# First full raw kernel: bit-faithful tanh recurrence over five engines, then top-4 routed FFN with fixed expert shares

A Trainium2 kernel in raw Bass, reviewed for correctness before it was run.

## The reference

~~~python
import numpy as np
import jax
import jax.numpy as jnp
def _softmax(x, axis=-1):
    return jax.nn.softmax(x, axis=axis)
def _gelu(x):
    return jax.nn.gelu(x, approximate=True)
def _silu(x):
    return jax.nn.silu(x)
def _sigmoid(x):
    return jax.nn.sigmoid(x)
def _layernorm(x, axis=-1, eps=1e-05):
    m = jnp.mean(x, axis=axis, keepdims=True)
    v = jnp.var(x, axis=axis, keepdims=True)
    return (x - m) / jnp.sqrt(v + eps)
def _scatter_add(tgt, idx, src, axis=0):
    return tgt.at[idx].add(src)
def _segment_sum(src, seg, n):
    return jax.ops.segment_sum(src, seg, n)
kernel_name = 'mk_adaln_ffn_d1_seqx_r4_ef16b6'
def setup_inputs(seed: int=0):
    np.random.seed(seed)
    _w = jnp.asarray
    def _rec_inputs():
        import jax
        import jax.numpy as jnp
        _rk = jax.random.key(seed)
        x = -7.109e-05 + 0.9999 * jax.random.normal(jax.random.fold_in(_rk, 1), (2, 1024, 256), jnp.float32)
        _lenS = 1024 - jax.random.randint(jax.random.fold_in(_rk, 7), (2,), 0, max(1, 1024 // 4) + 1, jnp.int32)
        _lenS2 = 1024 - jax.random.randint(jax.random.fold_in(_rk, 8), (2,), 0, max(1, 1024 // 4) + 1, jnp.int32)
        cond_1024 = -0.00356592 + 0.997978 * jax.random.normal(jax.random.fold_in(_rk, 11), (2, 256), jnp.float32)
        return (x, cond_1024)
    x, cond_1024 = _rec_inputs()
    def _L0_cond_setup():
        import jax, jax.numpy as jnp
        import numpy as np
        import math
        N, T, D, H = (128, 128, 256, 256)
        key = jax.random.key(seed)
        k1, k2, k3, k4 = jax.random.split(key, 4)
        x = jax.random.normal(k1, (N, T, D), dtype=jnp.float32)
        h0 = jax.random.normal(k2, (N, H), dtype=jnp.float32)
        Wx = jax.random.normal(k3, (D, H), dtype=jnp.float32) / math.sqrt(D)
        Wh = jax.random.normal(k4, (H, H), dtype=jnp.float32) / math.sqrt(H)
        b = jnp.zeros((H,), dtype=jnp.float32)
        return {'x': x, 'h0': h0, 'Wx': Wx, 'Wh': Wh, 'b': b}
    _L0_cond_all = _L0_cond_setup()
    _L0_cond_in = {k: v for k, v in _L0_cond_all.items() if k in ('Wx', 'Wh', 'b')}
    del _L0_cond_all
    def _L0_ffn_setup():
        import jax, jax.numpy as jnp
        import numpy as np
        TOP_K = 4
        key = jax.random.key(seed)
        ks = jax.random.split(key, 8)
        B, S, D, I, E = (4, 512, 256, 128, 16)
        scale = 0.05
        return {'x': jax.random.normal(ks[0], (B, S, D), dtype=jnp.float32), 'router_w': jax.random.normal(ks[1], (E, D), dtype=jnp.float32) * scale, 'w1_w': jax.random.normal(ks[2], (E, I, D), dtype=jnp.float32) * scale, 'w1_b': jax.random.normal(ks[3], (E, I), dtype=jnp.float32) * scale, 'w2_w': jax.random.normal(ks[4], (E, D, I), dtype=jnp.float32) * scale, 'w2_b': jax.random.normal(ks[5], (E, D), dtype=jnp.float32) * scale, 'w3_w': jax.random.normal(ks[6], (E, I, D), dtype=jnp.float32) * scale, 'w3_b': jax.random.normal(ks[7], (E, I), dtype=jnp.float32) * scale}
    _L0_ffn_all = _L0_ffn_setup()
    _L0_ffn_in = {k: v for k, v in _L0_ffn_all.items() if k in ('router_w', 'w1_w', 'w1_b', 'w2_w', 'w2_b', 'w3_w', 'w3_b')}
    del _L0_ffn_all
    return {'x': x, 'cond_1024': cond_1024, 'L0_cond_Wx': _L0_cond_in['Wx'], 'L0_cond_Wh': _L0_cond_in['Wh'], 'L0_cond_b': _L0_cond_in['b'], 'L0_ffn_router_w': _L0_ffn_in['router_w'], 'L0_ffn_w1_w': _L0_ffn_in['w1_w'], 'L0_ffn_w1_b': _L0_ffn_in['w1_b'], 'L0_ffn_w2_w': _L0_ffn_in['w2_w'], 'L0_ffn_w2_b': _L0_ffn_in['w2_b'], 'L0_ffn_w3_w': _L0_ffn_in['w3_w'], 'L0_ffn_w3_b': _L0_ffn_in['w3_b']}
def reference(x, cond_1024, L0_cond_Wx, L0_cond_Wh, L0_cond_b, L0_ffn_router_w, L0_ffn_w1_w, L0_ffn_w1_b, L0_ffn_w2_w, L0_ffn_w2_b, L0_ffn_w3_w, L0_ffn_w3_b):
    import jax
    import jax.numpy as jnp
    def _L0_cond_ref(x, h0, Wx, Wh, b):
        import jax, jax.numpy as jnp
        import numpy as np
        import math
        N, T, D, H = (128, 128, 256, 256)
        xw = jnp.einsum('ntd,dh->nth', x, Wx) + b
        def step(h_prev, xw_t):
            h_next = jnp.tanh(xw_t + h_prev @ Wh)
            return (h_next, h_next)
        _, hs = jax.lax.scan(step, h0, jnp.swapaxes(xw, 0, 1))
        return jnp.swapaxes(hs, 0, 1)
    def _L0_ffn_ref(x, router_w, w1_w, w1_b, w2_w, w2_b, w3_w, w3_b):
        import jax, jax.numpy as jnp
        import numpy as np
        TOP_K = 4
        B, S, D = x.shape
        E = router_w.shape[0]
        K = TOP_K
        scores = jax.nn.softmax(jnp.einsum('bsd,ed->bse', x, router_w), axis=-1)
        top_scores, sel = jax.lax.top_k(scores, K)
        sel_flat = sel.reshape(B, S * K)
        ts_flat = top_scores.reshape(B, S * K)
        idxs = jnp.argsort(sel_flat, axis=-1, stable=True)
        ts = jnp.take_along_axis(ts_flat, idxs, axis=-1)
        tok = idxs // K
        xs = jnp.take_along_axis(x, tok[:, :, None], axis=1)
        T = S * K // E
        xs = xs.reshape(B, E, T, D).transpose(1, 0, 2, 3).reshape(E, B * T, D)
        h1 = jnp.einsum('end,eid->eni', xs, w1_w) + w1_b[:, None, :]
        h3 = jnp.einsum('end,eid->eni', xs, w3_w) + w3_b[:, None, :]
        h = jax.nn.silu(h1) * h3
        out = jnp.einsum('eni,edi->end', h, w2_w) + w2_b[:, None, :]
        out = out.reshape(E, B, T, D).transpose(1, 0, 2, 3).reshape(B, S * K, D)
        out = out * ts[:, :, None]
        res = jax.vmap(lambda t, o: jnp.zeros((S, D), x.dtype).at[t].add(o))(tok, out)
        return res
    x = x + _L0_ffn_ref(_L0_cond_ref(x, cond_1024, L0_cond_Wx, L0_cond_Wh, L0_cond_b), L0_ffn_router_w, L0_ffn_w1_w, L0_ffn_w1_b, L0_ffn_w2_w, L0_ffn_w2_b, L0_ffn_w3_w, L0_ffn_w3_b)
    return x
_drawn_inputs = setup_inputs
def setup_inputs(seed=0):
    import zlib
    import numpy as np
    out = dict(_drawn_inputs(seed))
    spreads = {'L0_cond_b': (0.0, 0.533)}
    factors = {'cond_1024': 8.0,
     'L0_cond_Wh': 2.705,
     'L0_ffn_w1_w': 2.677,
     'L0_ffn_w1_b': 8.0,
     'L0_ffn_w2_b': 4.789,
     'L0_ffn_w3_b': 8.0}
    for name, (base, spread) in spreads.items():
        noise = np.random.default_rng([zlib.crc32(name.encode()), seed]).standard_normal(out[name].shape)
        drawn = base * np.exp(spread * noise) if base else spread * noise
        out[name] = jnp.asarray(drawn.astype(out[name].dtype))
    for name, factor in factors.items():
        out[name] = (out[name] * factor).astype(out[name].dtype)
    return out
~~~

## The kernel

A first version; none has passed the check yet.

The kernel reproduces the fp32 recurrence rounding for rounding, since its gain makes it sensitive to the last bit. Products are split Dekker-style, fused accumulation is rebuilt with round-to-odd sums and two corrective scans, and tanh is the rational approximation evaluated with ScalarE's fused scale-and-bias. The router, expert projections and weighted combination follow, with large buffers aliased to fit SBUF. Engines are ordered by explicit semaphores whose targets are computed from the trip number.

~~~python
from contextlib import ExitStack
import concourse.bass as bass
from concourse import mybir
P = 128
NB, T, D, E, I, K = 2, 1024, 256, 16, 128, 4
DC = D // P
GW = D // 4
BLK = 128
NBLK = T // BLK
BT = BLK * NB
NTOK = NB * T
TILES = NTOK // P
SHARE = T * K // E
SHARE_BITS = SHARE.bit_length() - 1
SMALLEST = 2.0 ** -126
SPLIT = 4097.0
CHAINS = DC * 2 * NB
COLS = DC * NB
NUDGE = 2.0 ** -24 * (1 + 2.0 ** -10)
TANH_NUM = (-2.76076847742355e-16, 2.00018790482477e-13, -8.60467152213735e-11, 5.12229709037114e-08,
            1.48572235717979e-05, 6.37261928875436e-04, 4.89352455891786e-03)
TANH_DEN = (1.19825839466702e-06, 1.18534705686654e-04, 2.26843463243900e-03, 4.89352518554385e-03)
TANH_BOUND = 7.99881172180175781
TANH_SMALL = 0.0004
ROW_LINKS, PRODUCT_LINKS, SUM_LINKS, TANH_LINKS = 38, 6, 28, 9
assert SHARE == 1 << SHARE_BITS
def program(nc, xT, x_tok, h0, WxT, WhT, b, rw, w1, w1_b, w2, w2_b, w3, w3_b, ident, tri, par, iota, out):
    f32, i32, u32 = mybir.dt.float32, mybir.dt.int32, mybir.dt.uint32
    ACT = mybir.ActivationFunctionType
    ALU = mybir.AluOpType
    AX = mybir.AxisListType
    with ExitStack() as ctx:
        def sbuf(name, shape, dt=f32):
            return ctx.enter_context(nc.sbuf_tensor(name, shape, dt))
        def psum(name):
            return ctx.enter_context(nc.psum_tensor(name, [P, 512], f32))
        def sem(name):
            return ctx.enter_context(nc.semaphore(name))
        identity = sbuf("identity", [P, P])
        router = sbuf("router", [P, DC, E])
        up = sbuf("up", [P, E, 2, DC, I])
        up_b = sbuf("up_b", [P, 2, E])
        down = sbuf("down", [P, E, D])
        down_b = sbuf("down_b", [E, D])
        earlier = sbuf("earlier", [P, P])
        same = sbuf("same", [P, P])
        expert_no = sbuf("expert_no", [P, E])
        consts = sbuf("consts", [P, len(TANH_NUM) + len(TANH_DEN)])
        ones = sbuf("ones", [P, P])
        one = sbuf("one", [P, 1])
        states = sbuf("states", [P, DC, NTOK])
        prev = sbuf("prev", [P, DC, BT])
        parts = sbuf("parts", [P, 3, COLS])
        small = sbuf("small", [P, 12, COLS])
        pre, clipped, sq, num, den, inv, neg_den, quot, rem, is_small, kept, rest_of = (small[:, i] for i in range(12))
        silu = sbuf("silu", [P, 2, BT])
        hidden = sbuf("hidden", [P, E, NTOK])
        logits = sbuf("logits", [P, TILES, E])
        probs = sbuf("probs", [P, TILES, E])
        stat = sbuf("stat", [P, 3, TILES])
        top = sbuf("top", [P, TILES, 8])
        top_i = sbuf("top_i", [P, TILES, 8], u32)
        top_f = sbuf("top_f", [P, TILES, 8])
        chosen = sbuf("chosen", [P, E, TILES])
        place = sbuf("place", [P, E, TILES])
        place_i = sbuf("place_i", [P, E, TILES], i32)
        dealt = sbuf("dealt", [P, K, TILES])
        comb = sbuf("comb", [P, TILES, E])
        comb_t = sbuf("comb_t", [P, 2, E])
        flat_hidden = hidden[:].rearrange("p e n -> p (e n)")
        taken = [0]
        def take(size):
            taken[0] += size
            assert taken[0] <= E * NTOK
            return flat_hidden[:, taken[0] - size:taken[0]]
        xw = take(DC * NTOK).rearrange("p (o n) -> p o n", o=DC)
        wx, wx_hi, wx_lo = (take(DC * D).rearrange("p (o k) -> p o k", o=DC) for _ in range(3))
        wh, wh_hi, wh_lo = (take(CHAINS * P).rearrange("p (o m) -> p o m", o=DC) for _ in range(3))
        bias = take(DC)
        first_scratch = taken[0]
        x_row = take(2 * NTOK).rearrange("p (s n) -> p s n", s=2)
        x_hi, x_lo, row_ph, row_pl, row_s, row_e, row_t, row_v = (take(NTOK) for _ in range(8))
        row_bit = take(NTOK).bitcast(i32)
        taken[0] = first_scratch
        diag = take(3 * COLS * P).rearrange("p (a j m) -> p a j m", a=3, j=COLS)
        pair_size = CHAINS * (P + 1) * 2
        sums = [take(pair_size) for _ in range(2)]
        drops = take(CHAINS * P * 2)
        ph, pl, s_, e_, t_, v_ = (take(CHAINS * P) for _ in range(6))
        bit = take(CHAINS * P).bitcast(i32)
        flat_states = states[:].rearrange("p c n -> p (c n)")
        is_k = flat_states[:, 0:K * E * TILES].rearrange("p (k e t) -> p k e t", k=K, e=E)
        work = flat_states[:, K * E * TILES:2 * K * E * TILES].rearrange("p (k e t) -> p k e t", k=K, e=E)
        comb_T = flat_states[0:E, K * E * TILES:K * E * TILES + 2 * P].rearrange("e (s n) -> e s n", s=2)
        ones_scan = flat_states[:, 2 * K * E * TILES:2 * K * E * TILES + E * TILES]
        up_flat = up[:].rearrange("p e w c i -> p (e w c i)")
        staged = up_flat[:, 0:2 * E * P].rearrange("p (s e n) -> p s e n", s=2, e=E)
        rest = up_flat[:, 2 * E * P:]
        acc = rest[:, 0:4 * D].rearrange("p (s a d) -> p s a d", s=2, a=2)
        x_res = rest[:, 4 * D:6 * D].rearrange("p (s d) -> p s d", s=2)
        result = rest[:, 6 * D:8 * D].rearrange("p (s d) -> p s d", s=2)
        comb_T_all = rest[0:E, 8 * D:8 * D + NTOK]
        spread = [psum("spread0"), psum("spread1"), psum("spread2")]
        h1_ps = [psum("h1_0"), psum("h1_1")]
        h3_ps = [psum("h3_0"), psum("h3_1")]
        lg_ps = psum("lg_ps")
        down_ps = [h1_ps[0], h3_ps[0], h1_ps[1], h3_ps[1]]
        earlier_ps, same_ps = spread[0][:, 0:E * TILES], spread[1][:, 0:E * TILES]
        combT_ps, b2_ps = [*spread, lg_ps], lg_ps[:, 0:D]
        TQ = TILES // len(combT_ps)
        BANKS = len(down_ps)
        PAIRS = E // 2
        rec_loaded, ffn_loaded, row_loaded = sem("rec_loaded"), sem("ffn_loaded"), [sem("row_loaded0"), sem("row_loaded1")]
        row_link, row_added = sem("row_link"), sem("row_added")
        product_link, sum_link, tanh_link, horner_link = sem("product_link"), sem("sum_link"), sem("tanh_link"), sem("horner_link")
        consts_ready, ones_set = sem("consts_ready"), sem("ones_set")
        parts_ready, spread_ready = sem("parts_ready"), sem("spread_ready")
        diag_ready = [sem("diag_ready0"), sem("diag_ready1"), sem("diag_ready2")]
        sq_ready, den_ready, num_ready = sem("sq_ready"), sem("den_ready"), sem("num_ready")
        quot_ready, tanh_ready, prev_ready = sem("quot_ready"), sem("tanh_ready"), sem("prev_ready")
        h1_made, h3_made, silu_made, hidden_made = sem("h1_made"), sem("h3_made"), sem("silu_made"), sem("hidden_made")
        lg_made, lg_copied = sem("lg_made"), sem("lg_copied")
        shifted, exp_made, chosen_ready, counted = sem("shifted"), sem("exp_made"), sem("chosen_ready"), sem("counted")
        dve_step, ones_ready, one_ready = sem("dve_step"), sem("ones_ready"), sem("one_ready")
        tile_staged, comb_staged, combT_made, combT_copied = sem("tile_staged"), sem("comb_staged"), sem("combT_made"), sem("combT_copied")
        b2_made, b2_added, down_made, down_used = sem("b2_made"), sem("b2_added"), sem("down_made"), sem("down_used")
        acc0_step = sem("acc0_step")
        xres_loaded = [sem("xres_loaded0"), sem("xres_loaded1")]
        tile_done, stored = sem("tile_done"), [sem("stored0"), sem("stored1")]
        REC_LOADS, FFN_LOADS = 13, 10
        FREE = 2
        LG_FREE = 1
        def waits(eng, s, value):
            if not isinstance(value, int) or value > 0:
                eng.wait_ge(s, value)
        def is_int(v):
            return isinstance(v, int)
        def tokens(blk):
            return slice(blk * BT, blk * BT + BT) if is_int(blk) else bass.ds(blk * BT, BT)
        block = ctx.enter_context(nc.Block())
        @block.sync
        def _(sp):
            for o in range(DC):
                rows = slice(o * P, o * P + P)
                sp.dma_start(wx[:, o], WxT[rows]).then_inc(rec_loaded, 16)
                for n in range(NB):
                    sp.dma_start(wh[:, o].rearrange("p (c n k) -> p c n k", c=DC, n=NB)[:, :, n],
                                 WhT[rows].rearrange("p (c k) -> p c k", c=DC)).then_inc(rec_loaded, 16)
                sp.dma_start(parts[:, 0, o * NB:o * NB + NB], h0[rows]).then_inc(rec_loaded, 16)
                sp.dma_start(bias[:, o:o + 1], b[rows]).then_inc(rec_loaded, 16)
            sp.dma_start(identity[:], ident).then_inc(rec_loaded, 16)
            sp.dma_start(earlier[:], tri).then_inc(rec_loaded, 16)
            sp.dma_start(same[:], par).then_inc(rec_loaded, 16)
            def load_row(k, slot):
                one_row = slice(k, k + 1) if is_int(k) else bass.ds(k, 1)
                sp.dma_start(x_row[:, slot], xT[one_row, :].to_broadcast([P, NTOK])).then_inc(row_loaded[slot], 16)
            for slot in range(2):
                load_row(slot, slot)
            sp.dma_start(router[:], rw.rearrange("(c p) n -> p c n", p=P)).then_inc(ffn_loaded, 16)
            for w, src in enumerate((w1, w3)):
                for c in range(DC):
                    sp.dma_start(up[:, :, w, c, :], src[c * P:c * P + P].rearrange("p (e i) -> p e i", e=E)).then_inc(ffn_loaded, 16)
            for w, src in enumerate((w1_b, w3_b)):
                sp.dma_start(up_b[:, w, :], src).then_inc(ffn_loaded, 16)
            sp.dma_start(down[:], w2.rearrange("i (e d) -> i e d", e=E)).then_inc(ffn_loaded, 16)
            sp.dma_start(down_b[:], w2_b).then_inc(ffn_loaded, 16)
            sp.dma_start(expert_no[:], iota).then_inc(ffn_loaded, 16)
            with sp.Fori(1, D // 2) as v:
                for slot in range(2):
                    sp.wait_ge(row_added, 2 * v - 1 + slot)
                    load_row(2 * v + slot, slot)
            sp.wait_ge(h3_made, NBLK * E)
            for slot in range(2):
                sp.dma_start(x_res[:, slot], x_tok[slot * P:slot * P + P]).then_inc(xres_loaded[slot], 16)
            def store(tile, slot):
                rows = slice(tile * P, tile * P + P) if is_int(tile) else bass.ds(tile * P, P)
                sp.wait_ge(tile_done, tile + 1)
                sp.dma_start(out[rows], result[:, slot]).then_inc(stored[slot], 16)
            with sp.Fori(0, TILES // 2 - 1) as v:
                for slot in range(2):
                    store(2 * v + slot, slot)
                    sp.wait_ge(stored[slot], 16 * (v + 1))
                    sp.dma_start(x_res[:, slot], x_tok[bass.ds((2 * v + 2 + slot) * P, P)]).then_inc(xres_loaded[slot], 16)
            for slot in range(2):
                store(TILES - 2 + slot, slot)
            for slot in range(2):
                sp.wait_ge(stored[slot], 16 * (TILES // 2))
        @block.tensor
        def _(pe):
            def spread_state(t):
                for a in range(3):
                    pe.wait_ge(diag_ready[a], t + 1)
                    nc.tensor.matmul(spread[a][:, 0:COLS * P], ones[:], diag[:, a].rearrange("p j m -> p (j m)"),
                                     start=True, stop=True).then_inc(spread_ready, 1)
            def up_part(blk, e, part):
                w, half, c = part // (2 * DC), part // DC % 2, part % DC
                cols = slice(half * P, half * P + P)
                ps, used, made = ((h1_ps, silu_made, h1_made), (h3_ps, hidden_made, h3_made))[w]
                if half == 0 and c == 0:
                    waits(pe, used, blk * E + e - 1 + FREE)
                mm = nc.tensor.matmul(ps[e % 2][:, cols], up[:, e, w, c, :], prev[:, c, cols], start=c == 0, stop=c == DC - 1)
                if half == 1 and c == DC - 1:
                    mm.then_inc(made, 1)
            def router_part(blk, j):
                if j == 0:
                    waits(pe, lg_copied, blk + LG_FREE)
                for c in range(DC):
                    mm = nc.tensor.matmul(lg_ps[:, j * E:j * E + E], prev[:, c, j * P:j * P + P], router[:, c, :],
                                          start=c == 0, stop=c == DC - 1)
                if j == 1:
                    mm.then_inc(lg_made, 1)
            pe.wait_ge(ones_set, 1)
            with pe.Fori(0, T) as t:
                spread_state(t)
            pe.wait_ge(ffn_loaded, 16 * FFN_LOADS)
            with pe.Fori(0, NBLK - 1) as blk:
                pe.wait_ge(prev_ready, blk + 1)
                for j in range(2):
                    router_part(blk, j)
                for e in range(E):
                    for part in range(4 * DC):
                        up_part(blk, e, part)
            pe.wait_ge(prev_ready, NBLK)
            for j in range(2):
                router_part(NBLK - 1, j)
            for e in range(E):
                for part in range(4 * DC):
                    up_part(NBLK - 1, e, part)
            pe.wait_ge(chosen_ready, 1)
            flat = chosen[:].rearrange("p e t -> p (e t)")
            nc.tensor.matmul(earlier_ps, earlier[:], flat, start=True, stop=True)
            nc.tensor.matmul(same_ps, same[:], flat, start=True, stop=True).then_inc(counted, 1)
            pe.wait_ge(down_used, BANKS)
            for tile in range(TILES):
                n = tile % TQ * P
                mm = nc.tensor.transpose(combT_ps[tile // TQ][0:E, n:n + P], comb[:, tile, :], identity[:])
                if tile % TQ == TQ - 1:
                    mm.then_inc(combT_made, 1)
            with pe.Fori(0, TILES // 2) as v:
                for slot in range(2):
                    tile = 2 * v + slot
                    pe.wait_ge(tile_staged, tile + 1)
                    for pair in range(PAIRS):
                        bank = down_ps[pair % BANKS]
                        pe.wait_ge(down_used, tile * PAIRS + pair + 1)
                        for q in range(2):
                            mm = nc.tensor.matmul(bank[:, q * D:q * D + D], staged[:, slot, 2 * pair + q, :],
                                                  down[:, 2 * pair + q, :], start=True, stop=True)
                        mm.then_inc(down_made, 1)
                        if pair == BANKS:
                            pe.wait_ge(comb_staged, tile + 1)
                            nc.tensor.matmul(b2_ps, comb_T[:, slot], down_b[:], start=True, stop=True).then_inc(b2_made, 1)
        @block.scalar
        def _(act):
            def silu_of(blk, e):
                waits(act, h1_made, blk * E + e + 1)
                waits(act, hidden_made, blk * E + e - 1 + FREE)
                nc.scalar.activation(silu[:, e % 2], h1_ps[e % 2][:, 0:BT], ACT.Silu, bias=up_b[:, 0, e:e + 1]).then_inc(silu_made, 1)
            def horner(out, coeff):
                for j in range(COLS):
                    ins = nc.scalar.activation(out[:, j:j + 1], sq[:, j:j + 1], ACT.Identity, scale=out[:, j:j + 1], bias=coeff)
                return ins
            NUM, DEN = len(TANH_NUM), len(TANH_DEN)
            def coeff(i):
                return consts[:, i:i + 1]
            act.wait_ge(rec_loaded, 16 * REC_LOADS)
            act.wait_ge(consts_ready, NUM + DEN)
            with act.Fori(0, T) as t:
                act.wait_ge(parts_ready, t + 1)
                for j in range(COLS):
                    ins = nc.scalar.activation(diag[:, 1, j], identity[:], ACT.Identity, scale=parts[:, 1, j:j + 1])
                ins.then_inc(diag_ready[1], 1)
                act.wait_ge(sq_ready, t + 1)
                nc.scalar.activation(num, sq, ACT.Identity, scale=TANH_NUM[0], bias=coeff(1))
                nc.scalar.activation(den, sq, ACT.Identity, scale=TANH_DEN[0], bias=coeff(NUM + 1)).then_inc(horner_link, 1)
                act.wait_ge(horner_link, t * (NUM - 2) + 1)
                horner(num, coeff(2))
                horner(den, coeff(NUM + 2)).then_inc(horner_link, 1)
                act.wait_ge(horner_link, t * (NUM - 2) + 2)
                horner(num, coeff(3)).then_inc(horner_link, 1)
                horner(den, coeff(NUM + 3)).then_inc(den_ready, 1)
                for i in range(4, NUM):
                    act.wait_ge(horner_link, t * (NUM - 2) + i - 1)
                    ins = horner(num, coeff(i))
                    ins.then_inc(num_ready if i == NUM - 1 else horner_link, 1)
                act.wait_ge(quot_ready, t + 1)
                for j in range(COLS):
                    ins = nc.scalar.activation(rem[:, j:j + 1], quot[:, j:j + 1], ACT.Identity, scale=neg_den[:, j:j + 1], bias=num[:, j:j + 1])
                ins.then_inc(horner_link, 1)
                act.wait_ge(horner_link, t * (NUM - 2) + NUM - 2)
                for j in range(COLS):
                    ins = nc.scalar.activation(quot[:, j:j + 1], rem[:, j:j + 1], ACT.Identity, scale=inv[:, j:j + 1], bias=quot[:, j:j + 1])
                ins.then_inc(tanh_ready, 1)
            act.wait_ge(ffn_loaded, 16 * FFN_LOADS)
            with act.Fori(0, NBLK - 1) as blk:
                nc.scalar.preload_act_table_set("silu_and_others")
                for e in range(E):
                    silu_of(blk, e)
            for e in range(E):
                silu_of(NBLK - 1, e)
                if e == 1:
                    act.wait_ge(shifted, 1)
                    nc.scalar.activation(probs[:], logits[:], ACT.Exp).then_inc(exp_made, 1)
            def stage_hidden(tile, slot):
                cols = slice(tile * P, tile * P + P) if is_int(tile) else bass.ds(tile * P, P)
                nc.scalar.copy(staged[:, slot], hidden[:, :, cols]).then_inc(tile_staged, 1)
            def stage_comb(tile, slot):
                cols = slice(tile * P, tile * P + P) if is_int(tile) else bass.ds(tile * P, P)
                one_tile = slice(tile, tile + 1) if is_int(tile) else bass.ds(tile, 1)
                nc.scalar.copy(comb_t[:, slot], comb[:, one_tile, :].rearrange("p t e -> p (t e)"))
                nc.scalar.copy(comb_T[:, slot], comb_T_all[:, cols]).then_inc(comb_staged, 1)
            act.wait_ge(h3_made, NBLK * E)
            act.wait_ge(hidden_made, NBLK * E + FREE)
            for slot in range(2):
                stage_hidden(slot, slot)
            for i, bank in enumerate(combT_ps):
                act.wait_ge(combT_made, i + 1)
                nc.scalar.copy(comb_T_all[:, i * TQ * P:(i + 1) * TQ * P], bank[0:E, :]).then_inc(combT_copied, 1)
            act.wait_ge(combT_copied, len(combT_ps))
            for slot in range(2):
                stage_comb(slot, slot)
            with act.Fori(1, TILES // 2) as v:
                for slot in range(2):
                    act.wait_ge(down_made, (2 * v + slot - 1) * PAIRS)
                    stage_hidden(2 * v + slot, slot)
                    act.wait_ge(tile_done, 2 * v + slot - 1)
                    stage_comb(2 * v + slot, slot)
        @block.gpsimd
        def _(pool):
            def copy(dst, src):
                ones = one[:]
                while len(ones.shape) < len(dst.shape):
                    ones = ones.unsqueeze(1)
                return nc.gpsimd.tensor_tensor(out=dst, in0=src, in1=ones.to_broadcast(list(dst.shape)), op=ALU.mult)
            for i, value in enumerate(TANH_NUM + TANH_DEN):
                nc.gpsimd.memset(consts[:, i:i + 1], value).then_inc(consts_ready, 1)
            nc.gpsimd.memset(ones[:], 1.0).then_inc(ones_set, 1)
            nc.gpsimd.memset(one[:], 1.0).then_inc(one_ready, 1)
            pool.wait_ge(one_ready, 1)
            pool.wait_ge(rec_loaded, 16 * REC_LOADS)
            with pool.Fori(0, T) as t:
                pool.wait_ge(parts_ready, t + 1)
                nc.gpsimd.tensor_tensor(out=diag[:, 2], in0=identity[:].unsqueeze(1).to_broadcast([P, COLS, P]),
                                        in1=parts[:, 2].unsqueeze(2).to_broadcast([P, COLS, P]), op=ALU.mult).then_inc(diag_ready[2], 1)
            pool.wait_ge(parts_ready, T + 1)
            copy(prev[:], states[:, :, tokens(0)]).then_inc(prev_ready, 1)
            with pool.Fori(1, NBLK) as blk:
                pool.wait_ge(h3_made, blk * E)
                pool.wait_ge(lg_made, blk)
                copy(prev[:], states[:, :, tokens(blk)]).then_inc(prev_ready, 1)
            pool.wait_ge(prev_ready, NBLK)
            nc.gpsimd.memset(ones_scan, 1.0).then_inc(ones_ready, 1)
        @block.vector
        def _(dve):
            done = [0]
            def link(ins):
                done[0] += 1
                ins.then_inc(dve_step, 1)
                dve.wait_ge(dve_step, done[0])
            def links(semaphore, first):
                count = [0]
                def linked(ins):
                    count[0] += 1
                    ins.then_inc(semaphore, 1)
                    dve.wait_ge(semaphore, first + count[0])
                return linked, count
            def tt(out, a, c, op):
                return nc.vector.tensor_tensor(out=out, in0=a, in1=c, op=op)
            def stt(out, a, scalar, c, op0, op1):
                return nc.vector.scalar_tensor_tensor(out=out, in0=a, scalar=scalar, in1=c, op0=op0, op1=op1)
            def halves(hi, lo, x, linked):
                linked(stt(lo, x, SPLIT, x, ALU.mult, ALU.subtract))
                linked(stt(hi, x, SPLIT, lo, ALU.mult, ALU.subtract))
                return tt(lo, x, hi, ALU.subtract)
            def add_product(r, lo, a, ph, pl, s, e, t, v, bit, odd, linked):
                linked(tt(s, a, ph, ALU.add))
                linked(tt(e, s, a, ALU.subtract))
                linked(tt(t, s, e, ALU.subtract))
                tt(t, a, t, ALU.subtract)
                linked(tt(e, ph, e, ALU.subtract))
                linked(tt(e, t, e, ALU.add))
                linked(tt(v, e, pl, ALU.add))
                if odd:
                    linked(tt(e, v, e, ALU.subtract))
                    nc.vector.tensor_single_scalar(out=bit, in_=v.bitcast(i32), scalar=1, op=ALU.bitwise_and)
                    linked(tt(e, pl, e, ALU.subtract))
                    nc.vector.tensor_scalar(out=t, in0=bit, scalar1=-NUDGE, scalar2=NUDGE, op0=ALU.mult, op1=ALU.add)
                    linked(stt(e, e, 2.0 ** 126, v, ALU.mult, ALU.mult))
                    linked(stt(e, e, 1.0, t, ALU.min, ALU.mult))
                    linked(stt(e, e, -NUDGE, v, ALU.max, ALU.mult))
                    linked(tt(v, v, e, ALU.add))
                last = tt(r, s, v, ALU.add)
                if lo is not None:
                    linked(last)
                    linked(tt(e, r, s, ALU.subtract))
                    last = tt(lo, v, e, ALU.subtract)
                return last
            def input_row(k, slot):
                linked, count = links(row_link, k * ROW_LINKS)
                col = bass.ds(k, 1)
                x = x_row[:, slot]
                linked(halves(x_hi, x_lo, x, linked))
                for o in range(DC):
                    w, hi, lo = wx[:, o, col], wx_hi[:, o, col], wx_lo[:, o, col]
                    linked(nc.vector.tensor_scalar(out=row_ph, in0=x, scalar1=w, scalar2=None, op0=ALU.mult))
                    linked(stt(row_pl, x_hi, hi, row_ph, ALU.mult, ALU.subtract))
                    linked(stt(row_pl, x_hi, lo, row_pl, ALU.mult, ALU.add))
                    linked(stt(row_pl, x_lo, hi, row_pl, ALU.mult, ALU.add))
                    linked(stt(row_pl, x_lo, lo, row_pl, ALU.mult, ALU.add))
                    last = add_product(xw[:, o], None, xw[:, o], row_ph, row_pl, row_s, row_e, row_t, row_v, row_bit, True, linked)
                    if o < DC - 1:
                        linked(last)
                last.then_inc(row_added, 1)
                dve.wait_ge(row_added, k + 1)
                assert count[0] == ROW_LINKS, count
            def by_chain(x):
                return x.rearrange("p (h k) -> p h k", h=CHAINS)
            def pairs(x):
                return x.rearrange("p (h k two) -> p h k two", h=CHAINS, two=2)
            def step(t):
                tt(diag[:, 0], identity[:].unsqueeze(1).to_broadcast([P, COLS, P]),
                   parts[:, 0].unsqueeze(2).to_broadcast([P, COLS, P]), ALU.mult).then_inc(diag_ready[0], 1)
                linked, count = links(product_link, t * PRODUCT_LINKS)
                shape = [P, DC, COLS * P]
                h, h_hi, h_lo = (spread[a][:, 0:COLS * P].unsqueeze(1).to_broadcast(shape) for a in range(3))
                by_o = [x.rearrange("p (o m) -> p o m", o=DC) for x in (ph, pl, s_, e_, t_)]
                dve.wait_ge(spread_ready, 3 * t + 1)
                tt(by_o[0], h, wh, ALU.mult)
                dve.wait_ge(spread_ready, 3 * t + 2)
                tt(by_o[1], h_hi, wh_hi, ALU.mult)
                linked(tt(by_o[2], h_hi, wh_lo, ALU.mult))
                linked(tt(pl, pl, ph, ALU.subtract))
                dve.wait_ge(spread_ready, 3 * t + 3)
                tt(by_o[3], h_lo, wh_hi, ALU.mult)
                linked(tt(pl, pl, s_, ALU.add))
                tt(by_o[4], h_lo, wh_lo, ALU.mult)
                linked(tt(pl, pl, e_, ALU.add))
                linked(tt(pl, pl, t_, ALU.add))
                for i in range(CHAINS):
                    ins = nc.vector.tensor_tensor_scan(out=pairs(sums[0])[:, i, 1:, 0], data0=by_chain(ph)[:, i], data1=by_chain(pl)[:, i],
                                                       initial=0.0, op0=ALU.add, op1=ALU.add)
                linked(ins)
                assert count[0] == PRODUCT_LINKS, count
                linked, count = links(sum_link, t * SUM_LINKS)
                for i, (guess, better) in enumerate(((sums[0], sums[1]), (sums[1], sums[0]))):
                    r, lo = pairs(guess)[:, :, 0:P, 1], pairs(drops)[:, :, :, 0]
                    linked(add_product(r, lo, pairs(guess)[:, :, 0:P, 0], *(by_chain(x) for x in (ph, pl, s_, e_, t_, v_, bit)),
                                       odd=i == 1, linked=linked))
                    for j in range(CHAINS):
                        at = j * (P + 1) * 2
                        ins = nc.vector.tensor_tensor_scan(out=better[:, at + 1:at + 1 + 2 * P], data0=guess[:, at:at + 2 * P],
                                                           data1=drops[:, j * 2 * P:(j + 1) * 2 * P], initial=0.0,
                                                           op0=ALU.subtract, op1=ALU.subtract)
                    linked(ins)
                halves_of = pairs(sums[0])[:, :, P, 0].rearrange("p (o c n) -> p o c n", o=DC, c=DC)
                now = bass.ds(t * NB, NB)
                by_batch = [x.rearrange("p (o n) -> p o n", o=DC) for x in (pre, parts[:, 0])]
                linked(tt(by_batch[0], halves_of[:, :, 0], halves_of[:, :, 1], ALU.add))
                linked(tt(by_batch[0], xw[:, :, now], by_batch[0], ALU.add))
                assert count[0] == SUM_LINKS, count
                linked, count = links(tanh_link, t * TANH_LINKS)
                linked(nc.vector.tensor_scalar(out=clipped, in0=pre, scalar1=TANH_BOUND, scalar2=-TANH_BOUND, op0=ALU.min, op1=ALU.max))
                tt(sq, clipped, clipped, ALU.mult).then_inc(sq_ready, 1)
                linked(nc.vector.tensor_single_scalar(out=is_small, in_=clipped, scalar=-TANH_SMALL, op=ALU.is_gt))
                linked(stt(is_small, clipped, TANH_SMALL, is_small, ALU.is_lt, ALU.mult))
                tt(kept, is_small, clipped, ALU.mult)
                nc.vector.tensor_scalar(out=rest_of, in0=is_small, scalar1=-1.0, scalar2=1.0, op0=ALU.mult, op1=ALU.add)
                dve.wait_ge(den_ready, t + 1)
                nc.vector.reciprocal(out=inv, in_=den)
                nc.vector.tensor_scalar(out=neg_den, in0=den, scalar1=-1.0, scalar2=None, op0=ALU.mult)
                dve.wait_ge(num_ready, t + 1)
                linked(tt(num, num, clipped, ALU.mult))
                tt(quot, num, inv, ALU.mult).then_inc(quot_ready, 1)
                dve.wait_ge(tanh_ready, t + 1)
                linked(tt(quot, quot, rest_of, ALU.mult))
                linked(tt(parts[:, 0], quot, kept, ALU.add))
                linked(nc.vector.tensor_copy(states[:, :, now], by_batch[1]))
                halves(parts[:, 1], parts[:, 2], parts[:, 0], linked).then_inc(parts_ready, 1)
                dve.wait_ge(parts_ready, t + 2)
                assert count[0] == TANH_LINKS, count
            def hidden_of(blk, e):
                dve.wait_ge(h3_made, blk * E + e + 1)
                dve.wait_ge(silu_made, blk * E + e + 1 + FREE)
                nc.vector.scalar_tensor_tensor(out=hidden[:, e, tokens(blk)], in0=h3_ps[e % 2][:, 0:BT], scalar=up_b[:, 1, e:e + 1],
                                               in1=silu[:, e % 2], op0=ALU.add, op1=ALU.mult).then_inc(hidden_made, 1)
            def copy_logits(blk):
                dve.wait_ge(lg_made, blk + 1)
                tiles = slice(2 * blk, 2 * blk + 2) if is_int(blk) else bass.ds(2 * blk, 2)
                nc.vector.tensor_copy(logits[:, tiles, :], lg_ps[:, 0:2 * E].rearrange("p (t e) -> p t e", t=2)).then_inc(lg_copied, 1)
            nc.vector.memset(h1_ps[0][:, 0:1], 0.0).then_inc(silu_made, FREE)
            nc.vector.memset(h3_ps[0][:, 0:1], 0.0).then_inc(hidden_made, FREE)
            nc.vector.memset(lg_ps[:, 0:1], 0.0).then_inc(lg_copied, LG_FREE)
            link(nc.vector.memset(xw, 0.0))
            dve.wait_ge(rec_loaded, 16 * REC_LOADS)
            link(halves(wx_hi, wx_lo, wx, link))
            link(halves(wh_hi, wh_lo, wh, link))
            with dve.Fori(0, D // 2) as v:
                for slot in range(2):
                    dve.wait_ge(row_loaded[slot], 16 * (v + 1))
                    input_row(2 * v + slot, slot)
            for o in range(DC):
                link(nc.vector.tensor_scalar(out=xw[:, o], in0=xw[:, o], scalar1=bias[:, o:o + 1], scalar2=None, op0=ALU.add))
            for x in sums:
                link(nc.vector.memset(x, 0.0))
            link(nc.vector.memset(drops, 0.0))
            halves(parts[:, 1], parts[:, 2], parts[:, 0], link).then_inc(parts_ready, 1)
            dve.wait_ge(parts_ready, 1)
            with dve.Fori(0, T) as t:
                step(t)
            dve.wait_ge(ffn_loaded, 16 * FFN_LOADS)
            with dve.Fori(0, NBLK - 1) as blk:
                copy_logits(blk)
                for e in range(E):
                    hidden_of(blk, e)
            LAST = NBLK - 1
            def over_e(x):
                return x.unsqueeze(2).to_broadcast([P, TILES, E])
            copy_logits(LAST)
            dve.wait_ge(lg_copied, NBLK + LG_FREE)
            link(nc.vector.tensor_reduce(out=stat[:, 0], in_=logits[:], axis=AX.X, op=ALU.max))
            nc.vector.tensor_tensor(out=logits[:], in0=logits[:], in1=over_e(stat[:, 0]), op=ALU.subtract).then_inc(shifted, 1)
            for e in range(3):
                hidden_of(LAST, e)
            dve.wait_ge(exp_made, 1)
            link(nc.vector.tensor_reduce(out=stat[:, 1], in_=probs[:], axis=AX.X, op=ALU.add))
            link(nc.vector.reciprocal(out=stat[:, 2], in_=stat[:, 1]))
            link(nc.vector.tensor_tensor(out=probs[:], in0=probs[:], in1=over_e(stat[:, 2]), op=ALU.mult))
            link(nc.vector.scalar_tensor_tensor(out=probs[:], in0=probs[:], scalar=SMALLEST, in1=probs[:], op0=ALU.is_ge, op1=ALU.mult))
            hidden_of(LAST, 3)
            for half in range(2):
                for t in range(half * TILES // 2, (half + 1) * TILES // 2):
                    last = nc.vector.max(out=top[:, t], in_=probs[:, t])
                link(last)
                hidden_of(LAST, 4 + 2 * half)
                for t in range(half * TILES // 2, (half + 1) * TILES // 2):
                    last = nc.vector.max_index(out=top_i[:, t], in_max=top[:, t], in_values=probs[:, t])
                link(last)
                hidden_of(LAST, 5 + 2 * half)
            link(nc.vector.tensor_copy(top_f[:], top_i[:]))
            shape = [P, K, E, TILES]
            def per_slot(x):
                return x.unsqueeze(2).to_broadcast(shape)
            def slots(x):
                return x[:, :, 0:K].rearrange("p t k -> p k t")
            experts = expert_no[:].unsqueeze(1).unsqueeze(3).to_broadcast(shape)
            dve.wait_ge(ones_ready, 1)
            link(nc.vector.tensor_tensor(out=is_k, in0=experts, in1=per_slot(slots(top_f)), op=ALU.is_equal))
            nc.vector.tensor_reduce(out=chosen[:], in_=is_k.rearrange("p k e t -> p e t k"), axis=AX.X, op=ALU.add).then_inc(chosen_ready, 1)
            for e in range(8, E):
                hidden_of(LAST, e)
            dve.wait_ge(counted, 1)
            dve.wait_ge(ones_ready, 1)
            flat = place[:].rearrange("p e t -> p (e t)")
            link(nc.vector.tensor_tensor_scan(out=flat, data0=ones_scan, data1=same_ps, initial=0.0, op0=ALU.mult, op1=ALU.add))
            link(nc.vector.tensor_tensor(out=flat, in0=flat, in1=same_ps, op=ALU.subtract))
            link(nc.vector.tensor_tensor(out=flat, in0=flat, in1=earlier_ps, op=ALU.add))
            link(nc.vector.tensor_copy(place_i[:], place[:]))
            link(nc.vector.tensor_single_scalar(out=place_i[:], in_=place_i[:], scalar=SHARE_BITS, op=ALU.arith_shift_right))
            link(nc.vector.tensor_copy(place[:], place_i[:]))
            link(nc.vector.tensor_tensor(out=work, in0=is_k, in1=place[:].unsqueeze(1).to_broadcast(shape), op=ALU.mult))
            link(nc.vector.tensor_reduce(out=dealt[:], in_=work.rearrange("p k e t -> p k t e"), axis=AX.X, op=ALU.add))
            link(nc.vector.tensor_tensor(out=work, in0=experts, in1=per_slot(dealt[:]), op=ALU.is_equal))
            link(nc.vector.tensor_tensor(out=work, in0=work, in1=per_slot(slots(top)), op=ALU.mult))
            nc.vector.tensor_reduce(out=comb[:], in_=work.rearrange("p k e t -> p t e k"), axis=AX.X, op=ALU.add).then_inc(down_used, BANKS)
            with dve.Fori(0, TILES // 2) as v:
                for slot in range(2):
                    tile = 2 * v + slot
                    dve.wait_ge(comb_staged, tile + 1)
                    for pair in range(PAIRS):
                        n = tile * PAIRS + pair
                        bank = down_ps[pair % BANKS]
                        a, c = acc[:, slot], comb_t[:, slot]
                        e = 2 * pair
                        dve.wait_ge(down_made, n + 1)
                        if pair == 0:
                            dve.wait_ge(xres_loaded[slot], 16 * (v + 1))
                            nc.vector.scalar_tensor_tensor(out=a[:, 0], in0=bank[:, 0:D], scalar=c[:, e:e + 1], in1=x_res[:, slot],
                                                           op0=ALU.mult, op1=ALU.add).then_inc(acc0_step, 1)
                            nc.vector.tensor_scalar(out=a[:, 1], in0=bank[:, D:2 * D], scalar1=c[:, e + 1:e + 2], scalar2=None,
                                                    op0=ALU.mult).then_inc(down_used, 1)
                        else:
                            dve.wait_ge(acc0_step, n)
                            nc.vector.scalar_tensor_tensor(out=a[:, 0], in0=bank[:, 0:D], scalar=c[:, e:e + 1], in1=a[:, 0],
                                                           op0=ALU.mult, op1=ALU.add).then_inc(acc0_step, 1)
                            dve.wait_ge(down_used, BANKS + n)
                            nc.vector.scalar_tensor_tensor(out=a[:, 1], in0=bank[:, D:2 * D], scalar=c[:, e + 1:e + 2], in1=a[:, 1],
                                                           op0=ALU.mult, op1=ALU.add).then_inc(down_used, 1)
                    dve.wait_ge(b2_made, tile + 1)
                    dve.wait_ge(acc0_step, (tile + 1) * PAIRS)
                    nc.vector.tensor_tensor(out=a[:, 0], in0=a[:, 0], in1=b2_ps, op=ALU.add).then_inc(b2_added, 1)
                    dve.wait_ge(down_used, BANKS + (tile + 1) * PAIRS)
                    dve.wait_ge(b2_added, tile + 1)
                    nc.vector.tensor_tensor(out=result[:, slot], in0=a[:, 0], in1=a[:, 1], op=ALU.add).then_inc(tile_done, 1)
def kernel(x, cond_1024, L0_cond_Wx, L0_cond_Wh, L0_cond_b, L0_ffn_router_w, L0_ffn_w1_w, L0_ffn_w1_b,
           L0_ffn_w2_w, L0_ffn_w2_b, L0_ffn_w3_w, L0_ffn_w3_b):
    import numpy as np
    import concourse.bacc as bacc
    from concourse.bass_utils import run_bass_kernel_spmd
    def first_layer(w):
        return w.transpose(2, 0, 1).reshape(D, E * I)
    p = np.arange(P)
    same = (p[:, None] - p[None]) % NB == 0
    arrays = {
        "xT": x.transpose(2, 1, 0).reshape(D, NTOK),
        "x_tok": x.transpose(1, 0, 2).reshape(NTOK, D),
        "h0": cond_1024.T,
        "WxT": L0_cond_Wx.T,
        "WhT": L0_cond_Wh.T,
        "b": L0_cond_b[:, None],
        "rw": L0_ffn_router_w.T,
        "w1": first_layer(L0_ffn_w1_w),
        "w1_b": L0_ffn_w1_b.T,
        "w2": L0_ffn_w2_w.transpose(2, 0, 1).reshape(I, E * D),
        "w2_b": L0_ffn_w2_b,
        "w3": first_layer(L0_ffn_w3_w),
        "w3_b": L0_ffn_w3_b.T,
        "ident": np.eye(P, dtype=np.float32),
        "tri": (same & (p[:, None] < p[None])).astype(np.float32),
        "par": same.astype(np.float32),
        "iota": np.tile(np.arange(E, dtype=np.float32), (P, 1)),
    }
    arrays = {k: np.ascontiguousarray(v) for k, v in arrays.items()}
    nc = bacc.Bacc("TRN2", target_bir_lowering=False, num_devices=1)
    ins = [nc.dram_tensor(k, v.shape, mybir.dt.float32, kind="ExternalInput").ap() for k, v in arrays.items()]
    out = nc.dram_tensor("out", (NTOK, D), mybir.dt.float32, kind="ExternalOutput").ap()
    program(nc, *ins, out)
    r = run_bass_kernel_spmd(nc, [arrays], core_ids=[0])
    return np.ascontiguousarray(r.results[0]["out"].reshape(T, NB, D).transpose(1, 0, 2))
~~~

## The check

The check is the build for the chip, then a run in the instruction-level simulator with its race detector on. The run must end, and the outputs must be finite and agree with the reference within bounds. The ways it can end:

A. it passes
B. a data race: two accesses to the same memory (SBUF, PSUM or DRAM) that nothing orders, a PSUM bank conflict among them
C. a semaphore race: a wait that different increments can meet, or an increment or clear that is not ordered with a wait and can change what the wait sees
D. deadlock or hang: instructions wait on each other for ever, whether the build finds the cycle, the simulator stops, or the run times out
E. NaN or inf turns up in an output or on the way
F. wrong values: finite, but they differ from the reference by more than the check allows
G. a read of memory that was never written or still holds another tile's data, or an access out of bounds
H. the build refuses the kernel: no space, an operand or instruction that the hardware rules do not allow, or a check of the builder such as low-precision accumulation
I. the chip stops the program with an error

## The review, before the run

**Space.** The SBUF tensors sum to about 212,640 bytes per partition, against roughly 212,992 usable. That is tight but fits with 32- or 64-byte padding. `take` peaks at 31,234 of 32,768 elements. PSUM uses exactly eight banks.

**Loads.** `rec_loaded` gets 2·5+3 = 13 transfers and `ffn_loaded` gets 10; both are waited on only at the full total. Each `row_loaded[slot]` has one DMA in flight, because the reload waits on `row_added` at `2 * v - 1 + slot`. Safe.

**VectorE chains.**
- `input_row`: 3 + 2·17 + 1 = 38 links.
- Products: 6 links.
- Sums: 10 + 16 + 2 = 28 links.
- Tanh: 9 links.

These match the constants and the asserts. The largest semaphore value is 28·1024 = 28,672. Instructions left unlinked are each covered by the wait on a later VectorE instruction before their result is read.

**Spread loop.** VectorE rewrites `parts` only after `spread_ready` reaches 3t+3, so all three diagonal builders have finished reading. PE overwrites `spread[a]` only after `diag_ready[a]`, which follows the next `parts_ready`. Safe.

**ScalarE tanh chain.** This deserves the least trust. Every same-engine read-after-write here rests on `horner_link`, with base `t * (NUM - 2)`. `NUM` is 7, so the stride is 5. The increments in one trip are:
1. the first `den` activation;
2. `horner(den, coeff(NUM + 2))`;
3. `horner(num, coeff(3))`;
4. the loop at i=4;
5. the loop at i=5 (i=6 goes to `num_ready`);
6. the last `rem` activation.

That is six increments against a stride of five. No assert guards this count, unlike the VectorE chains.

In trip 0 the first five waits (1 to 5) are correct. After the `rem` writes the code waits for `t * (NUM - 2) + NUM - 2`, which is 5. That value was already reached at i=5 and was observed before i=6. The sixth increment, which signals `rem`, is never awaited. The next activation reads `rem[:, j:j + 1]`, just written on the same engine, with nothing ordering the two. `quot_ready` does not help, because it precedes the `rem` writes.

In trip 1 the semaphore starts at 6 and the first wait asks for 5+1 = 6. It is already met, so `horner(num, coeff(2))` reads `num` unsynchronised after the activation that writes it. The surplus grows by one each trip, and after a few trips none of these waits holds anything.

Queue order on an engine does not close this. The Trainium skill's page "VectorE: DVE Perf Modes" says a same-engine read-after-write needs a semaphore, and reports stale reads, including a ScalarE result used as the next operation's scale. The code follows the same rule elsewhere, for example `act.wait_ge(combT_copied, len(combT_ps))` before `stage_comb`.

All increments come from one engine in order, so this is a data race on `rem`, `num` and `den`, not a contest between increments. The waits are too weak, so they cannot hang.

**FFN.** With `FREE` = 2, PE's wait n+1 frees the h1 and h3 banks after use n−2. The `silu` slots match. `prev` is rewritten only after `h3_made` and `lg_made`. Safe.

**Combine.** `down_used` starts at 4, and wait n+1 matches reuse of four banks. `b2_ps` is rewritten only after VectorE has consumed pair 0 of the same tile, hence after the previous tile's `b2_added`. `staged`, `acc` and `x_res` overwrite `up` only after `h3_made` is complete. Safe.

**Numerics.** The two-sum, round-to-odd nudge and interleaved corrective scans work out on paper. Residual risks are the order of operands in the fast error term when |pl| > |e|, and the rounding of the refined division. A single different bit in the chaotic recurrence would matter, but the unordered accesses occur at the first time step.

**Uninitialised reads.** Element 0 of each chain in `sums` and the odd lane of `drops` are zeroed first. Safe.

Chances: A 5%, B 82%, C 4%, D 1%, E 1%, F 3%, G 1%, H 3%, I 0%.

Forecast: B

## The result

The version failed with a data race.

~~~text
RaceCondition: Single-core race (core 0)
READ(small) without proper synchronization with prior op WRITE(small) which is Activation instruction #35, but this READ is only synchronized with Activation instructions through #34.
Prior Instruction I-744 : ACT Activation wait:S[quot_ready]>=R[Activation_tmp_688] out=[dt.float32@small_set+32:[[48, 128], [1, 1]]] in=[dt.float32@small_set+28:[[48, 128], [1, 1]], dt.float32@small_set+12:[[48, 128], [1, 1]], dt.float32@small_set+24:[[48, 128], [1, 1]], 0] func=ActivationFunctionType.Identity 
Current Instruction I-749 : ACT Activation wait:S[horner_link]>=R[Activation_tmp_736] out=[dt.float32@small_set+28:[[48, 128], [1, 1]]] in=[dt.float32@small_set+32:[[48, 128], [1, 1]], dt.float32@small_set+28:[[48, 128], [1, 1]], dt.float32@small_set+20:[[48, 128], [1, 1]], 0] func=ActivationFunctionType.Identity 
~~~

## The repair

A later version passed the same check. Against the failing version:

~~~diff
--- before.py
+++ after.py
@@ -273,21 +273,21 @@
                 act.wait_ge(sq_ready, t + 1)
                 nc.scalar.activation(num, sq, ACT.Identity, scale=TANH_NUM[0], bias=coeff(1))
                 nc.scalar.activation(den, sq, ACT.Identity, scale=TANH_DEN[0], bias=coeff(NUM + 1)).then_inc(horner_link, 1)
-                act.wait_ge(horner_link, t * (NUM - 2) + 1)
+                act.wait_ge(horner_link, t * (NUM - 1) + 1)
                 horner(num, coeff(2))
                 horner(den, coeff(NUM + 2)).then_inc(horner_link, 1)
-                act.wait_ge(horner_link, t * (NUM - 2) + 2)
+                act.wait_ge(horner_link, t * (NUM - 1) + 2)
                 horner(num, coeff(3)).then_inc(horner_link, 1)
                 horner(den, coeff(NUM + 3)).then_inc(den_ready, 1)
                 for i in range(4, NUM):
-                    act.wait_ge(horner_link, t * (NUM - 2) + i - 1)
+                    act.wait_ge(horner_link, t * (NUM - 1) + i - 1)
                     ins = horner(num, coeff(i))
                     ins.then_inc(num_ready if i == NUM - 1 else horner_link, 1)
                 act.wait_ge(quot_ready, t + 1)
                 for j in range(COLS):
                     ins = nc.scalar.activation(rem[:, j:j + 1], quot[:, j:j + 1], ACT.Identity, scale=neg_den[:, j:j + 1], bias=num[:, j:j + 1])
                 ins.then_inc(horner_link, 1)
-                act.wait_ge(horner_link, t * (NUM - 2) + NUM - 2)
+                act.wait_ge(horner_link, t * (NUM - 1) + NUM - 1)
                 for j in range(COLS):
                     ins = nc.scalar.activation(quot[:, j:j + 1], rem[:, j:j + 1], ACT.Identity, scale=inv[:, j:j + 1], bias=quot[:, j:j + 1])
                 ins.then_inc(tanh_ready, 1)
~~~

## Which parts matter

Each of these was run through the same check:

- only the part of the repair at lines 276 to 279 (from `act.wait_ge(horner_link, t * (NUM - 2) + 1)`) of the failing version: failed with a data race, as before
- only the part of the repair at lines 283 to 283 (from `act.wait_ge(horner_link, t * (NUM - 2) + i - 1)`) of the failing version: failed with a data race, as before
- only the part of the repair at lines 290 to 290 (from `act.wait_ge(horner_link, t * (NUM - 2) + NUM - 2)`) of the failing version: failed with a data race, as before
- the repair without its part at lines 276 to 279 (from `act.wait_ge(horner_link, t * (NUM - 2) + 1)`) of the failing version: failed with a data race, as before
- the repair without its part at lines 283 to 283 (from `act.wait_ge(horner_link, t * (NUM - 2) + i - 1)`) of the failing version: failed with a data race, as before
- the repair without its part at lines 290 to 290 (from `act.wait_ge(horner_link, t * (NUM - 2) + NUM - 2)`) of the failing version: failed with a data race, as before

## Why

The fault is a miscounted stride on `horner_link`, the semaphore by which ScalarE waits for its own earlier writes in the tanh part of each time step.

`NUM` is `len(TANH_NUM)`, which is 7. One trip of the loop increments `horner_link` six times:

1. the whole-row `den` activation;
2. `horner(den, coeff(NUM + 2))`;
3. `horner(num, coeff(3))`;
4. the `for i in range(4, NUM)` loop at i = 4;
5. the same loop at i = 5 (i = 6 goes to `num_ready`);
6. the last activation that writes `rem`.

Every wait on `horner_link` uses the base `t * (NUM - 2)`, a stride of 5, and the last wait asks for `t * (NUM - 2) + NUM - 2`. Two errors follow.

**Inside trip 0.** The waits for 1 to 5 are right. The wait after the `rem` activations asks for 5, which i = 5 already supplied and which the wait before i = 6 already saw. Increment 6, the one that reports `rem`, is not awaited in this trip.

The tool's message fits this trip. With `COLS` = 4, the activations counted from 1 are:

| Activations | Work |
|---|---|
| 1–4 | `diag` |
| 5, 6 | first `num`, `den` |
| 7–14 | `coeff(2)` and `coeff(NUM + 2)` |
| 15–22 | `coeff(3)` and `coeff(NUM + 3)` |
| 23–34 | i = 4, 5, 6 |
| 35–38 | `rem` |
| 39–42 | `quot` |

Number 35 is the write of `rem` column 0, at `small_set+32`. Its reader is the first `quot` activation, number 39, with `rem` as input and output at `small_set+28`. The wait on `quot_ready` covers numbers up to 34: number 34 raises `num_ready`, VectorE waits for it, and VectorE then raises `quot_ready`. Nothing covers 35, which is the message's "only synchronized with Activation instructions through #34".

**Across trips.** Trip 1 starts with the count at 6 and first waits for 5 + 1 = 6, already met. `horner(num, coeff(2))` and `horner(den, coeff(NUM + 2))` then read `num` and `den` with no wait on the activations that wrote them. The surplus grows by one each trip.

The repair makes the stride `NUM - 1` = 6 in all four waits and the final offset `NUM - 1` = 6. The waits of trip t are now 6t + 1 to 6t + 6, each asking for the increment that covers the writer it needs. This cures the ordering: the reader now waits for its writer.

The runs show that all three parts are needed; each alone fails, and the repair without any one of them fails.

- Without line 290, the last wait of trip 0 is still 5.
- Without lines 276 to 279, the first wait of trip 1 is still 6, met on entry.
- Without line 283, the i = 4 wait of trip 1 asks for 5 + 3 = 8, but the `horner(num, coeff(3))` it needs is increment 9.

Every changed line belongs to the cure.

The messages of the partial runs are not printed, so the places given for them here are derived from the counts above, not read from the tool. The repaired version passes, so nothing else in the kernel fails this check.

## On a chip

Possible but not shown: with the wait already met, only issue order separates the `rem` write from its read, and the page "VectorE: DVE Perf Modes" says AWS's compiler treats a same-engine read-after-write as needing a semaphore, and reports stale reads without one. The same page says one intervening DVE op removed the staleness in its measurements, and here at least one activation stands between each unordered write and its read (three between #35 and #39). No page measures this ScalarE pattern, so wrong values on a chip are a risk rather than a finding.

## The review in hindsight

The review was right, and the deciding step was listing the increments of one trip and setting the total against the base: "That is six increments against a stride of five." It then placed the first failure in trip 0 at the `rem` read, noting that the sixth increment "is never awaited" and that `quot_ready` "precedes the `rem` writes". The tool reported exactly that pair. It also noticed that VectorE's link counts carry asserts and this chain does not.

Choosing B over C was argued: one engine makes all the increments in order, so the waits are too weak and the conflict is over memory.

One flaw is real but did not affect the forecast. The review cites "a ScalarE result used as the next operation's scale" as evidence of stale reads. The page speaks of a ScalarE accumulator output, and adds that one intervening DVE op removed the staleness. In this code other activations stand between each of these writes and its read, so the page supports the rule but not a certain wrong value.

## What to carry to other kernels

When a wait's target is a trip number times a stride, list every increment that one trip makes on that semaphore, including one placed after the obvious inner loop, and check that the total equals the stride. Then check that each wait, the last of the trip included, asks for the increment that reports what its reader needs: a target that is too low does not hang, it can pass early and leave its reader unordered. An engine that reads its own earlier result needs a correctly counted wait or an explicit drain too, and when a base is wrong every wait built on it has to change together, as the partial runs show.
